# A change to a kernel

A Trainium2 kernel in raw Bass. Each change is traced through the code before it is run; then its result is given, and at the end why.

## The inputs

The reference program's inputs, by name, type and shape:

~~~text
L0_attn_x: float32 [1, 2048, 128]
L0_attn_Wq: float32 [128, 1024]
L0_attn_bq: float32 [1024]
L0_attn_Wk: float32 [128, 1024]
L0_attn_bk: float32 [1024]
L0_attn_Wv: float32 [128, 1024]
L0_attn_bv: float32 [1024]
L0_attn_Wo: float32 [1024, 128]
L0_attn_bo: float32 [128]
L0_ffn_gate_w: float32 [128, 8]
L0_ffn_w1: float32 [8, 128, 512]
L0_ffn_b1: float32 [8, 512]
L0_ffn_w2: float32 [8, 512, 128]
L0_ffn_b2: float32 [8, 128]
~~~

## The kernel

This version passes the check below. Parts that the changes do not touch are left out, as marked.

~~~python
import math
from contextlib import ExitStack
import numpy as np
import concourse.bass as bass
from concourse import mybir
ALU = mybir.AluOpType
ACT = mybir.ActivationFunctionType
F32 = mybir.dt.float32
F32R = mybir.dt.float32r
U32 = mybir.dt.uint32
P = 128
T, D = 2048, 128
H, DH = 16, 64
HD = H * DH
E, F = 8, 512
EPS = 1e-5
DEN_MIN = 1e-6
NC = T // P
SC = 4
NS = NC // SC
ST = SC * P
NP = H // 2
VW = DH + 1
CS = 2 * VW
GH = 4
NG = H // GH
FB = F // P
EJ = 2
QK_JOBS = 2 * NP
KN_JOBS = 2 * SC
BIG_JOBS = QK_JOBS + KN_JOBS
V_JOBS = 2 * SC
GROUPS = SC * NG
FRONT = []
# ... lines 35 to 41 left out
KT_DONE = NP
OT_AT, WO_AT, YT_AT, GATE_AT = ("qk", 2), ("qk", 4), ("qk", 11), ("qk", 14)
NORM_AFTER, YLOW_AFTER = 2, 5
def j_of(k):
    return sum(kind != "v" for kind, _ in FRONT[:k + 1])
STEPS = EJ * NS
def moe_block(nc, x, Wq, bq, Wk, bk, Wv, bv, Wo, bo, gate_w, w1, b1, w2, b2,
              c_rot, c_mask, c_ident, c_iota, out):
    with ExitStack() as ctx:
        def sb(name, shape, dt=F32):
            return ctx.enter_context(nc.sbuf_tensor(name, shape, dt))
        def sem(name):
            return ctx.enter_context(nc.semaphore(name))
        ps = ctx.enter_context(nc.psum_tensor("ps", [P, 8, 512], F32))
# ... lines 56 to 63 left out
        bcols = sb("bcols", [P, 2 * NP + E * FB])
# ... lines 65 to 69 left out
        ident = sb("ident", [P, P])
# ... lines 71 to 73 left out
        st6 = sb("st6", [P, NC, 6])
        rstd = sb("rstd", [P, NC + SC])
        veps = sb("veps", [P, NC])
        xh = sb("xh", [P, SC, D])
        xT_hi = sb("xT_hi", [P, ST], F32R)
        xT_lo = sb("xT_lo", [P, ST], F32R)
        qT = sb("qT", [P, NP, ST])
        kT = sb("kT", [P, NP, ST])
        kn = sb("kn", [P, SC, HD])
        w_in = [kn[:, k, :] for k in range(3)]
        vb = sb("vb", [P, 2, HD // 2])
        vcs = sb("vcs", [P, SC, H, 2, VW])
        cs4 = sb("cs4", [P, 2, SC])
        am = sb("am", [P, 2, 2, 2 * P])
        state = sb("state", [P, NP, CS])
        tc = sb("tc", [P, 2, 2, GH // 2, VW])
        tcs = sb("tcs", [P, 2, H, VW])
        rden = sb("rden", [P, 2, H])
# ... lines 92 to 102 left out
        yTall = sb("yTall", [P, 2, T], F32R)
# ... lines 104 to 108 left out
        holder = sb("holder", [P, 1])
        gap = sb("gap", [P, SC])
        th = sb("th", [P, SC])
        wts = sb("wts", [P, 2, SC])
        hot = sb("hot", [P, SC, E])
        comb = sb("comb", [P, SC, E])
        comb_all = sb("comb_all", [P, NC, E])
        combT = sb("combT", [E, SC, P])
        w1_in = sb("w1_in", [P, EJ, F])
        w1_hi = w_hi[0][:].rearrange("p (j f) -> p j f", j=EJ)
        w1_lo = w_lo[0][:].rearrange("p (j f) -> p j f", j=EJ)
        b1_now = sb("b1_now", [P, EJ * FB])
        w2_sb = sb("w2_sb", [P, EJ, FB, D])
        hT = qT[:].rearrange("p (a b) t -> p a b t", a=2)
        acc = x_sb
        x_in = [sem(f"x_in{k}") for k in range(NS)]
        c_in = sem("c_in")
        wl_in = [sem(f"wl_in{k}") for k in range(3)]
        brow_in = sem("brow_in")
        memsets = sem("memsets")
        bT_ps = sem("bT_ps")
        bT_ok = sem("bT_ok")
# ... lines 131 to 153 left out
        v_rot = sem("v_rot")
# ... lines 155 to 158 left out
        o_ps = sem("o_ps")
        tc_ok = sem("tc_ok")
        tcs_ok = sem("tcs_ok")
        st_ok = sem("st_ok")
# ... lines 163 to 174 left out
        yT_all = sem("yT_all")
# ... lines 176 to 178 left out
        comb_ok = sem("comb_ok")
        cT_ps = sem("cT_ps")
        cT_ok = sem("cT_ok")
        b2_ps = sem("b2_ps")
        acc0_ok = sem("acc0_ok")
        w1_load = [sem(f"w1_load{j}") for j in range(EJ)]
        w2_load = [sem(f"w2_load{j}") for j in range(EJ)]
        w1hi_ok = sem("w1hi_ok")
        w1lo_ok = sem("w1lo_ok")
        b1_ok = sem("b1_ok")
        h_ps = sem("h_ps")
        h_ok = sem("h_ok")
        y_ps = sem("y_ps")
        y_ok = sem("y_ok")
        stored = sem("stored")
        block = ctx.enter_context(nc.Block())
        f32 = lambda ap: ap.bitcast(F32)
        @block.sync
        def _(sp):
            xv = x.rearrange("a (c p) d -> p (a c) d", p=P)
            sp.dma_start(x_sb[:, 0:SC, :], xv[:, 0:SC, :]).then_inc(x_in[0], 16)
            sp.dma_start(w_in[1], Wk).then_inc(wl_in[1], 16)
            sp.dma_start(w_in[0], Wq).then_inc(wl_in[0], 16)
            sp.dma_start(w_in[2], Wv).then_inc(wl_in[2], 16)
            for k in range(1, NS):
                sp.dma_start(x_sb[:, k * SC:(k + 1) * SC, :], xv[:, k * SC:(k + 1) * SC, :]).then_inc(x_in[k], 16)
            sp.dma_start(wo_sb[:], Wo.rearrange("(b p) n -> p b n", p=P)).then_inc(c_in, 16)
            for j in range(EJ):
                sp.dma_start(w1_in[:, j, :], w1[j]).then_inc(w1_load[j], 16)
                sp.dma_start(w2_sb[:, j, :, :], w2[j].rearrange("(b p) d -> p b d", p=P)).then_inc(w2_load[j], 16)
            with sp.Fori(1, E // EJ) as i:
                for j in range(EJ):
                    sp.wait_ge(w1hi_ok, i * EJ + (j + 1 - EJ))
                    sp.wait_ge(w1lo_ok, i * EJ + (j + 1 - EJ))
                    sp.dma_start(w1_in[:, j, :], w1[bass.ds(i * EJ + j, 1), :, :].rearrange("e d f -> d (e f)")
                                 ).then_inc(w1_load[j], 16)
                    sp.wait_ge(y_ps, i * STEPS + (j + 1 - EJ) * NS)
                    sp.dma_start(w2_sb[:, j, :, :], w2[bass.ds(i * EJ + j, 1), :, :].rearrange("e (b p) d -> p (e b) d", p=P)
                                 ).then_inc(w2_load[j], 16)
            ov = out.rearrange("a (c p) d -> p (a c) d", p=P)
            for k in range(NS):
                sp.wait_ge(y_ok, E * NS - NS + k + 1)
                sp.dma_start(ov[:, k * SC:(k + 1) * SC, :], acc[:, k * SC:(k + 1) * SC, :]).then_inc(stored, 16)
            sp.wait_ge(stored, 16 * NS)
        @block.gpsimd
        def _(pool):
            pool.memset(neg_half[:], -0.5).then_inc(memsets, 1)
            pool.memset(state[:], 0.0).then_inc(memsets, 1)
            pool.memset(x_sb[:, NC:, :], 0.0).then_inc(memsets, 1)
            pool.memset(mv[:, NC:, :], 0.0).then_inc(memsets, 1)
            pool.memset(rstd[:, NC:], 0.0).then_inc(memsets, 1)
            pool.wait_ge(memsets, 5)
            for k in range(NS):
                pool.wait_ge(var1, k + 1)
                pool.tensor_tensor(rstd[:, k * SC:(k + 1) * SC], veps[:, k * SC:(k + 1) * SC],
                                   neg_half[:, 0:SC], ALU.pow).then_inc(rstd1_ok, 1)
            def normalise(i, c):
                pool.wait_ge(rden_ok, i * SC + c + 1)
                if c >= 2:
                    pool.wait_ge(oT_ps, i * 2 * SC + 2 * (c - 1))
                pool.tensor_tensor(on[:, c % 2, :, :], tcs[:, c % 2, :, 0:DH],
                                   rden[:, c % 2, :, None].broadcast_to([P, H, DH]), ALU.mult
                                   ).then_inc(on_ok, 1)
            def tail(i):
                pool.wait_ge(var2, i + 1)
                pool.tensor_tensor(rstd2[:], veps2[:], neg_half[:, 0:SC], ALU.pow).then_inc(rstd2_ok, 1)
                pool.wait_ge(yThi_ok, i + 1)
                pool.tensor_copy(yTall[:, 0, bass.ds(i * ST, ST)], f32(yT_hi[:])).then_inc(yT_all, 1)
                pool.wait_ge(yTlo_ok, i + 1)
                pool.tensor_copy(yTall[:, 1, bass.ds(i * ST, ST)], f32(yT_lo[:])).then_inc(yT_all, 1)
            for c in range(SC):
                normalise(0, c)
            with pool.Fori(1, NS) as i:
                tail(i - 1)
                for c in range(SC):
                    if c < 2:
                        pool.wait_ge(oT_ps, (i - 1) * 2 * SC + 2 * (c + SC - 1))
                    normalise(i, c)
            tail(NS - 1)
        @block.scalar
        def _(act):
            act.dma_start(brows[0:NP, :], bq.rearrange("(r p) -> r p", p=P)).then_inc(brow_in, 16)
            act.dma_start(brows[NP:2 * NP, :], bk.rearrange("(r p) -> r p", p=P)).then_inc(brow_in, 16)
            act.dma_start(brows[2 * NP:, :], b1.rearrange("e (b p) -> (e b) p", p=P)).then_inc(brow_in, 16)
            act.dma_start(ident[:], c_ident).then_inc(brow_in, 16)
            act.dma_start(rot[:], c_rot.rearrange("p (a c) -> p a c", a=2)).then_inc(c_in, 16)
            act.dma_start(mask[:], c_mask).then_inc(c_in, 16)
            act.dma_start(bv_all[:], bv.rearrange("(a n) -> a n", a=1).broadcast_to([P, HD])).then_inc(c_in, 16)
            act.dma_start(bo_all[:], bo.rearrange("(a n) -> a n", a=1).broadcast_to([P, D])).then_inc(c_in, 16)
            act.dma_start(gate_sb[:], gate_w).then_inc(c_in, 16)
            act.dma_start(b2_sb[:], b2).then_inc(c_in, 16)
            act.dma_start(iota[:], c_iota).then_inc(c_in, 16)
            act.wait_ge(memsets, 1)
            act.activation(warm[:], neg_half[:, 0:1], ACT.Gelu)
            for k in (1, 0, 2):
                act.wait_ge(wl_in[k], 16)
                act.activation(w_hi[k][:], w_in[k], ACT.Copy).then_inc(whi_ok, 1)
                if k == 1:
                    act.wait_ge(bT_ps, 1)
                    act.activation(bcols[:], ps[:, 7, 0:2 * NP + E * FB], ACT.Copy).then_inc(bT_ok, 1)
                    act.wait_ge(xT_ps, 1)
                    act.activation(xT_hi[:], ps[:, 6, :], ACT.Copy).then_inc(xThi_ok, 1)
            act.wait_ge(c_in, 16 * 8)
            act.activation(gate_hi[:], gate_sb[:], ACT.Copy).then_inc(whi_ok, 1)
            act.wait_ge(bT_ok, 1)
            def turn_out(i, c):
                for half in range(2):
                    act.wait_ge(oT_ps, i * 2 * SC + 2 * c + half + 1)
                    act.activation(oT[:, c % 2, half * 4:half * 4 + 4, :],
                                   ps[:, 6 + half, :].rearrange("p (a b) -> p a b", b=P), ACT.Copy
                                   ).then_inc(oT_ok, 1)
            def front(i, tail):
                for k, (kind, j) in enumerate(FRONT):
                    if kind == "qk":
                        dst = (kT if j < NP else qT)[:, j % NP, :]
                        col = (NP if j < NP else 0) + j % NP
                        act.wait_ge(big_ps, i * BIG_JOBS + j_of(k))
                        act.activation(dst, ps[:, (j_of(k) - 1) % 4, :], ACT.Relu, bias=bcols[:, col:col + 1]
                                       ).then_inc(big_ok, 1)
                    if kind == "kn":
                        act.wait_ge(big_ps, i * BIG_JOBS + j_of(k))
                        act.activation(kn[:, j // 2, (j % 2) * 512:(j % 2) * 512 + 512], ps[:, (j_of(k) - 1) % 4, :],
                                       ACT.Copy).then_inc(big_ok, 1)
                    if tail and (kind, j) == OT_AT:
                        turn_out(i - 1, SC - 1)
                    if tail and (kind, j) == YT_AT:
                        act.wait_ge(yT_ps, i)
                        act.activation(yT_hi[:], ps[:, 6, :], ACT.Copy).then_inc(yThi_ok, 1)
            def x_turned(i):
                act.wait_ge(xT_ps, i + 1)
                act.activation(xT_hi[:], ps[:, 6, :], ACT.Copy).then_inc(xThi_ok, 1)
            def comb_turned(i):
                act.wait_ge(cT_ps, i + 1)
                act.activation(combT[:], ps[0:E, 7, :].rearrange("p (a b) -> p a b", b=P), ACT.Copy).then_inc(cT_ok, 1)
            def attention(i, tail):
                for n in range(GROUPS):
                    c, g = n // NG, n % NG
                    act.wait_ge(o_ps, i * GROUPS + n + 1)
                    if n >= 2:
                        act.wait_ge(tcs_ok, i * GROUPS + n - 1)
                    act.activation(tc[:, n % 2, :, :, :],
                                   ps[:, 2 + 2 * (n % 2):4 + 2 * (n % 2), 0:2 * CS]
                                   .rearrange("p a (b s v) -> p a b s v", b=2, s=2)[:, :, :, 0, :],
                                   ACT.Copy, scale=cs4[:, 0, c:c + 1]).then_inc(tc_ok, 1)
                    if tail and n == 1:
                        act.wait_ge(gap_ok, i)
                        act.activation(th[:], gap[:], ACT.Tanh, scale=0.5).then_inc(th_ok, 1)
                    if tail and n == 3:
                        comb_turned(i - 1)
                    if g == 2 and c >= 1:
                        turn_out(i, c - 1)
                    if n == GROUPS - 2:
                        x_turned(i + 1)
            front(0, False)
            attention(0, False)
            with act.Fori(1, NS) as i:
                front(i, True)
                attention(i, True)
            turn_out(NS - 1, SC - 1)
            act.wait_ge(yT_ps, NS)
            act.activation(yT_hi[:], ps[:, 6, :], ACT.Copy).then_inc(yThi_ok, 1)
            act.wait_ge(gap_ok, NS)
            act.activation(th[:], gap[:], ACT.Tanh, scale=0.5).then_inc(th_ok, 1)
            comb_turned(NS - 1)
            with act.Fori(0, E // EJ) as i:
                act.activation(b1_now[:], bcols[:, bass.ds(i * EJ * FB + 2 * NP, EJ * FB)], ACT.Copy).then_inc(b1_ok, 1)
                act.wait_ge(b1_ok, i + 1)
                for j in range(EJ):
                    act.wait_ge(w1_load[j], i * 16 + 16)
                    act.activation(w1_hi[:, j, :], w1_in[:, j, :], ACT.Copy).then_inc(w1hi_ok, 1)
                for n in range(STEPS):
                    j = n // NS
                    if n >= 2:
                        act.wait_ge(y_ps, i * STEPS + n - 1)
                    for b in range(FB):
                        act.wait_ge(h_ps, (i * STEPS + n) * FB + b + 1)
                        bank = (n * FB + b) % 4
                        act.activation(hT[:, n % 2, b, :], ps[:, bank, :], ACT.Gelu,
                                       bias=b1_now[:, j * FB + b:j * FB + b + 1]).then_inc(h_ok, 1)
                act.wait_ge(h_ok, i * STEPS * FB + STEPS * FB)
        @block.vector
        def _(dve):
            def norm1_stats(k):
                dve.wait_ge(x_in[k], 16)
                for c in range(k * SC, (k + 1) * SC):
                    last = dve.bn_stats(st6[:, c, :], x_sb[:, c, :])
# ... lines 365 to 372 left out
            def normed(i):
                for c in range(SC):
                    dve.tensor_scalar(xh[:, c, :], x_sb[:, bass.ds(i * SC + c, 1), :].rearrange("p a d -> p (a d)"),
                                      mv[:, bass.ds(i * SC + c, 1), 0], rstd[:, bass.ds(i * SC + c, 1)],
                                      ALU.subtract, ALU.mult).then_inc(xh_ok, 1)
            def low_half(k, count):
                dve.wait_ge(whi_ok, count)
                dve.tensor_tensor(w_lo[k][:], w_in[k], f32(w_hi[k][:]), ALU.subtract).then_inc(wlo_ok, 1)
            def angles(i):
                dve.tensor_copy(cs4[:], rot[:, :, bass.ds(i * SC, SC)]).then_inc(cs_ok, 1)
            def x_low(i):
                dve.wait_ge(xThi_ok, i + 1)
                dve.tensor_tensor(xT_lo[:], ps[:, 6, :], f32(xT_hi[:]), ALU.subtract).then_inc(xTlo_ok, 1)
            def ones_columns(i):
                dve.wait_ge(cs_ok, i + 1)
# ... lines 388 to 430 left out
            def residual(i, c):
                dve.wait_ge(wo_ps, i * SC + c + 1)
                dve.tensor_tensor(x2[:, c, :], ps[:, 7, 0:D], x2[:, c, :], ALU.add).then_inc(x2_ok, 1)
# ... lines 434 to 447 left out
            def normed2(i):
                dve.wait_ge(rstd2_ok, i + 1)
                for c in range(SC):
                    last = dve.tensor_scalar(yh[:, c, :], x2[:, c, :], mv2[:, c, 0:1], rstd2[:, c:c + 1],
                                             ALU.subtract, ALU.mult)
                last.then_inc(yh_ok, 1)
            def y_low(i):
                dve.wait_ge(yThi_ok, i + 1)
                dve.tensor_tensor(yT_lo[:], ps[:, 6, :], f32(yT_hi[:]), ALU.subtract).then_inc(yTlo_ok, 1)
            def best_two(i):
# ... lines 458 to 464 left out
                dve.wait_ge(top_ok, i + 1)
                dve.tensor_tensor(gap[:], top[:, :, 0], top[:, :, 1], ALU.subtract).then_inc(gap_ok, 1)
                for c in range(SC):
                    last = dve.max_index(idx[:, c, :], top[:, c, :], lg[:, c, :])
# ... lines 469 to 471 left out
            def combine(i):
                dve.wait_ge(th_ok, i + 1)
                dve.tensor_scalar(wts[:, 0, :], th[:], 0.5, 0.5, ALU.mult, ALU.add)
                dve.tensor_scalar(wts[:, 1, :], th[:], -0.5, 0.5, ALU.mult, ALU.add).then_inc(wts_ok, 1)
                dve.wait_ge(wts_ok, i + 1)
                for c in range(SC):
                    dve.tensor_scalar(hot[:, c, :], iota[:], idxf[:, c, 1:2], wts[:, 1, c:c + 1],
                                      ALU.is_equal, ALU.mult)
                    last = dve.tensor_scalar(comb[:, c, :], iota[:], idxf[:, c, 0:1], wts[:, 0, c:c + 1],
                                             ALU.is_equal, ALU.mult)
                last.then_inc(hot_ok, 1)
                dve.wait_ge(hot_ok, i + 1)
                dve.tensor_tensor(comb[:], comb[:], hot[:], ALU.add).then_inc(comb_ok, 1)
                dve.wait_ge(comb_ok, i + 1)
                dve.tensor_copy(comb_all[:, bass.ds(i * SC, SC), :], comb[:])
            def open_sum(i):
                dve.wait_ge(b2_ps, i + 1)
                dve.tensor_tensor(acc[:, bass.ds(i * SC, SC), :], ps[:, 6, :].rearrange("p (c d) -> p c d", d=D),
                                  x2[:], ALU.add).then_inc(acc0_ok, 1)
            def open_residual(i):
                dve.tensor_tensor(x2[:], x_sb[:, bass.ds(i * SC, SC), :],
                                  bo_all[:, None, :].broadcast_to([P, SC, D]), ALU.add).then_inc(x2_open, 1)
            def attention(i, tail):
                for n in range(GROUPS + 1):
                    if n == GROUPS:
                        x_low(i + 1)
                    if tail and n == 6:
                        open_sum(i - 1)
                        dve.wait_ge(acc0_ok, i)
                    if n < GROUPS:
                        masked(i, n)
                    if n >= 1:
                        taken(i, n - 1)
                    if tail and n == 1:
                        best_two(i - 1)
                    if tail and n == 3:
                        combine(i - 1)
                    if not tail and 1 <= n < NS:
                        norm1_stats(n)
                    if n == 7:
                        open_residual(i)
                    if n == 2 * NG:
                        if not tail:
                            dve.wait_ge(rstd1_ok, NS)
                        normed(i + 1)
                    if n % NG == 1 and n > 2 * NG:
                        if n // NG == 2:
                            dve.wait_ge(x2_open, i + 1)
                        residual(i, n // NG - 2)
                residual(i, SC - 2)
# ... lines 522 to 528 left out
            dve.wait_ge(whi_ok, 4)
            dve.tensor_tensor(gate_lo[:], gate_sb[:], f32(gate_hi[:]), ALU.subtract).then_inc(wlo_ok, 1)
            angles(0)
            ones_columns(0)
# ... lines 533 to 541 left out
                    if m == NORM_AFTER:
                        norm2(i - 1)
                        normed2(i - 1)
                    if m == YLOW_AFTER:
                        y_low(i - 1)
                attention(i, True)
            norm2(NS - 1)
            normed2(NS - 1)
            y_low(NS - 1)
            best_two(NS - 1)
            combine(NS - 1)
            open_sum(NS - 1)
            dve.wait_ge(acc0_ok, NS)
            with dve.Fori(0, E // EJ) as i:
                for j in range(EJ):
                    dve.wait_ge(w1hi_ok, i * EJ + j + 1)
                    dve.tensor_tensor(w1_lo[:, j, :], w1_in[:, j, :], f32(w1_hi[:, j, :]), ALU.subtract
                                      ).then_inc(w1lo_ok, 1)
                for n in range(STEPS):
                    j, s = n // NS, n % NS
                    dve.wait_ge(y_ps, i * STEPS + n + 1)
                    for c in range(SC):
                        k = s * SC + c
                        last = dve.scalar_tensor_tensor(
                            out=acc[:, k, :], in0=ps[:, 6 + n % 2, c * D:(c + 1) * D],
                            scalar=comb_all[:, k, bass.ds(i * EJ + j, 1)], in1=acc[:, k, :],
                            op0=ALU.mult, op1=ALU.add)
                    last.then_inc(y_ok, 1)
        @block.tensor
        def _(pe):
            mm = pe.matmul
            def split3(o, a, b, part_a, part_b):
                mm(o, part_a(a[0]), part_b(b[0]), start=True, stop=False)
                mm(o, part_a(a[0]), part_b(b[1]), start=False, stop=False)
                return mm(o, part_a(a[1]), part_b(b[0]), start=False, stop=True)
            def turn_x(i):
# ... lines 578 to 580 left out
                last.then_inc(xT_ps, 1)
            def front(i, tail):
                pe.wait_ge(xThi_ok, i + 1)
                pe.wait_ge(xTlo_ok, i + 1)
                for k, (kind, j) in enumerate(FRONT):
                    if kind == "v":
                        if not tail and j == 0:
                            pe.wait_ge(whi_ok, 4)
                            pe.wait_ge(wlo_ok, 4)
                        if tail and j == 0:
                            pe.wait_ge(tcs_ok, i * GROUPS)
                        if j >= 2:
                            pe.wait_ge(v_add, i * V_JOBS + j - 1)
                        c, half = j // 2, j % 2
                        split3(ps[:, 4 + j % 2, :], (xT_hi, xT_lo), (w_hi[2], w_lo[2]),
                               lambda t: t[:, c * P:(c + 1) * P], lambda t: t[:, half * 512:half * 512 + 512]
                               ).then_inc(v_ps, 1)
                        continue
                    if j_of(k) > 4:
                        pe.wait_ge(big_ok, i * BIG_JOBS + j_of(k) - 4)
                    bank = ps[:, (j_of(k) - 1) % 4, :]
                    if kind == "qk":
                        if not tail and j == 0:
                            pe.wait_ge(bT_ok, 1)
                        if not tail and j % NP == 0:
                            pe.wait_ge(whi_ok, 1 + j // NP)
                            pe.wait_ge(wlo_ok, 1 + j // NP)
                        w, b = 1 if j < NP else 0, j % NP
                        split3(bank, (w_hi[w], w_lo[w]), (xT_hi, xT_lo),
                               lambda t: t[:, b * P:(b + 1) * P], lambda t: t[:]).then_inc(big_ps, 1)
                    else:
                        if j == 0:
                            pe.wait_ge(big_ok, i * BIG_JOBS + KT_DONE)
                        for q in range(4):
                            last = pe.transpose(bank[:, q * P:(q + 1) * P],
                                                kT[:, (j % 2) * 4 + q, j // 2 * P:(j // 2 + 1) * P], ident[:])
                        last.then_inc(big_ps, 1)
                    if tail and (kind, j) == OT_AT:
                        turn_out(i - 1, SC - 1)
                    if tail and (kind, j) == WO_AT:
                        project(i - 1, SC - 1)
                    if tail and (kind, j) == YT_AT:
                        turn_y(i - 1)
                    if tail and (kind, j) == GATE_AT:
                        gate(i - 1)
                pe.wait_ge(big_ok, i * BIG_JOBS + BIG_JOBS)
# ... lines 627 to 666 left out
            def turn_out(i, c):
                pe.wait_ge(on_ok, i * SC + c + 1)
                for half in range(2):
                    if half == 1 and c >= 1:
                        pe.wait_ge(x2_ok, i * SC + c)
                    for q in range(4):
                        pr = half * 4 + q
                        last = pe.transpose(ps[:, 6 + half, q * P:(q + 1) * P],
                                            on[:, c % 2, 2 * pr:2 * pr + 2, :].rearrange("p h d -> p (h d)"),
                                            ident[:])
                    last.then_inc(oT_ps, 1)
            def project(i, c):
                pe.wait_ge(oT_ok, i * 2 * SC + 2 * c + 2)
                for pr in range(NP):
                    last = mm(ps[:, 7, 0:D], oT[:, c % 2, pr, :], wo_sb[:, pr, :], start=(pr == 0), stop=(pr == NP - 1))
                last.then_inc(wo_ps, 1)
            def turn_y(i):
                pe.wait_ge(yh_ok, i + 1)
                for c in range(SC):
                    last = pe.transpose(ps[:, 6, c * P:(c + 1) * P], yh[:, c, :], ident[:])
                last.then_inc(yT_ps, 1)
# ... lines 688 to 694 left out
            def turn_comb(i):
                pe.wait_ge(comb_ok, i + 1)
                for c in range(SC):
                    last = pe.transpose(ps[0:E, 7, c * P:(c + 1) * P], comb[:, c, :], ident[:])
                last.then_inc(cT_ps, 1)
            def biases(i):
                pe.wait_ge(cT_ok, i + 1)
                for c in range(SC):
                    last = mm(ps[:, 6, c * D:(c + 1) * D], combT[:, c, :], b2_sb[:], start=True, stop=True)
                last.then_inc(b2_ps, 1)
            def attention(i, tail):
                for n in range(GROUPS + 1):
                    if n < GROUPS:
                        scores(i, n)
                    if n >= 1:
                        outputs(i, n - 1)
                    if tail and n == 4:
                        turn_comb(i - 1)
                    if tail and n == 5:
                        biases(i - 1)
                    if n % NG == 2 and n >= NG:
                        if n // NG == 1 and tail:
                            pe.wait_ge(acc0_ok, i)
                        turn_out(i, n // NG - 1)
                    if n % NG == 0 and n >= 2 * NG:
                        project(i, n // NG - 2)
                    if n == GROUPS - 1:
                        pe.wait_ge(oT_ok, i * 2 * SC + 2 * (SC - 1))
                        turn_x(i + 1)
# ... lines 724 to 726 left out
            turn_x(0)
            front(0, False)
            attention(0, False)
            with pe.Fori(1, NS) as i:
                front(i, True)
                attention(i, True)
            pe.wait_ge(xThi_ok, NS + 1)
            pe.wait_ge(xTlo_ok, NS + 1)
            turn_out(NS - 1, SC - 1)
            project(NS - 1, SC - 1)
            turn_y(NS - 1)
            gate(NS - 1)
            turn_comb(NS - 1)
            biases(NS - 1)
            pe.wait_ge(acc0_ok, NS)
            pe.wait_ge(yT_all, 2 * NS)
            with pe.Fori(0, E // EJ) as i:
                def hidden(n):
                    j, s = n // NS, n % NS
                    if s == 0:
                        pe.wait_ge(w1lo_ok, i * EJ + j + 1)
                        pe.wait_ge(w1hi_ok, i * EJ + j + 1)
                    for b in range(FB):
                        k = n * FB + b
                        if k >= 4:
                            pe.wait_ge(h_ok, i * STEPS * FB + k - 3)
                        split3(ps[:, k % 4, :], (w1_hi, w1_lo), (0, 1),
                               lambda t: t[:, j, b * P:(b + 1) * P], lambda t: yTall[:, t, s * ST:(s + 1) * ST]
                               ).then_inc(h_ps, 1)
                def down(n):
                    j = n // NS
                    pe.wait_ge(h_ok, (i * STEPS + n + 1) * FB)
                    if n % NS == 0:
                        pe.wait_ge(w2_load[j], i * 16 + 16)
                    if n >= 2:
                        pe.wait_ge(y_ok, i * STEPS + n - 1)
                    for c in range(SC):
                        for b in range(FB):
                            last = mm(ps[:, 6 + n % 2, c * D:(c + 1) * D], hT[:, n % 2, b, c * P:(c + 1) * P],
                                      w2_sb[:, j, b, :], start=(b == 0), stop=(b == FB - 1))
                    last.then_inc(y_ps, 1)
                for n in range(STEPS + 1):
                    if n < STEPS:
                        hidden(n)
                    if n >= 1:
                        down(n - 1)
                pe.wait_ge(y_ok, i * STEPS + STEPS)
_INS = ["L0_attn_x", "L0_attn_Wq", "L0_attn_bq", "L0_attn_Wk", "L0_attn_bk", "L0_attn_Wv", "L0_attn_bv",
        "L0_attn_Wo", "L0_attn_bo", "L0_ffn_gate_w", "L0_ffn_w1", "L0_ffn_b1", "L0_ffn_w2", "L0_ffn_b2"]
def shape_constants():
    angles = np.float32(math.pi / (2.0 * T)) * np.arange(T, dtype=np.float32)
    rot = np.stack([np.cos(angles), np.sin(angles)]).astype(np.float32)
    rot = np.ascontiguousarray(rot.reshape(2, NC, P).transpose(2, 0, 1).reshape(P, 2 * NC))
    mask = np.tile(np.triu(np.ones((P, P), np.float32)), (1, 2))
    iota = np.tile(np.arange(E, dtype=np.float32), (P, 1))
    return {"c_rot": rot, "c_mask": mask, "c_ident": np.eye(P, dtype=np.float32), "c_iota": iota}
def kernel(**inputs):
    import concourse.bacc as bacc
    from concourse.bass_utils import run_bass_kernel_spmd
    nc = bacc.Bacc("TRN2", target_bir_lowering=False, num_devices=1)
    arrays = {f"in_{name}": np.ascontiguousarray(inputs[name]) for name in _INS}
    arrays.update(shape_constants())
    args = [nc.dram_tensor(n, a.shape, mybir.dt.from_np(a.dtype), kind="ExternalInput").ap()
            for n, a in arrays.items()]
    out = nc.dram_tensor("out", (1, T, D), F32, kind="ExternalOutput").ap()
    moe_block(nc, *args, out)
    r = run_bass_kernel_spmd(nc, [arrays], core_ids=[0])
    return r.results[0]["out"]
~~~

## The check

Each version is built for the chip and then run in the instruction-level simulator with its race detector on. The run must end, and the outputs must be finite and agree with the reference within bounds. A version can fail by a data race, a semaphore race, a deadlock, NaN or inf, wrong values, a read of memory that it has not written, or a refusal by the build. The simulator fills memory that was never written with NaN and refuses most reads of bytes that still belong to an earlier tile.

## Change 1, to the kernel above

~~~diff
--- before.py
+++ after.py
@@ -45,8 +45,11 @@
 def j_of(k):
     return sum(kind != "v" for kind, _ in FRONT[:k + 1])
 STEPS = EJ * NS
+AHEAD = 3
+def step(n):
+    return n % STEPS // NS, n % NS
 def moe_block(nc, x, Wq, bq, Wk, bk, Wv, bv, Wo, bo, gate_w, w1, b1, w2, b2,
-              c_rot, c_mask, c_ident, c_iota, out):
+              c_rot, c_mask, c_ident, c_iota, out, rows):
     with ExitStack() as ctx:
         def sb(name, shape, dt=F32):
             return ctx.enter_context(nc.sbuf_tensor(name, shape, dt))
@@ -77,12 +80,9 @@
         xh = sb("xh", [P, SC, D])
         xT_hi = sb("xT_hi", [P, ST], F32R)
         xT_lo = sb("xT_lo", [P, ST], F32R)
-        qT = sb("qT", [P, NP, ST])
-        kT = sb("kT", [P, NP, ST])
-        kn = sb("kn", [P, SC, HD])
-        w_in = [kn[:, k, :] for k in range(3)]
-        vb = sb("vb", [P, 2, HD // 2])
-        vcs = sb("vcs", [P, SC, H, 2, VW])
+        attn = ExitStack()
+        def sb_attn(name, shape):
+            return attn.enter_context(nc.sbuf_tensor(name, shape, F32))
         cs4 = sb("cs4", [P, 2, SC])
         am = sb("am", [P, 2, 2, 2 * P])
         state = sb("state", [P, NP, CS])
@@ -112,15 +112,28 @@
         wts = sb("wts", [P, 2, SC])
         hot = sb("hot", [P, SC, E])
         comb = sb("comb", [P, SC, E])
-        comb_all = sb("comb_all", [P, NC, E])
         combT = sb("combT", [E, SC, P])
         w1_in = sb("w1_in", [P, EJ, F])
         w1_hi = w_hi[0][:].rearrange("p (j f) -> p j f", j=EJ)
         w1_lo = w_lo[0][:].rearrange("p (j f) -> p j f", j=EJ)
         b1_now = sb("b1_now", [P, EJ * FB])
-        w2_sb = sb("w2_sb", [P, EJ, FB, D])
-        hT = qT[:].rearrange("p (a b) t -> p a b t", a=2)
+        w2_in = sb("w2_in", [P, EJ, FB, D])
         acc = x_sb
+        qT = sb_attn("qT", [P, NP, ST])
+        kT = sb_attn("kT", [P, NP, ST])
+        kn = sb_attn("kn", [P, SC, HD])
+        w_in = [kn[:, k, :] for k in range(3)]
+        vb = sb_attn("vb", [P, 2, HD // 2])
+        vcs = sb_attn("vcs", [P, SC, H, 2, VW])
+        attn.close()
+        hT = sb("hT", [P, FB, ST])
+        hT_hi = sb("hT_hi", [P, 2, FB, ST], F32R)
+        hT_lo = sb("hT_lo", [P, 2, FB, ST], F32R)
+        w2_hi = sb("w2_hi", [P, EJ, FB, D], F32R)
+        w2_lo = sb("w2_lo", [P, EJ, FB, D], F32R)
+        comb_row = sb("comb_row", [P, EJ, T])
+        part = sb("part", [P, 2, ST])
+        accT = sb("accT", [P, T])
         x_in = [sem(f"x_in{k}") for k in range(NS)]
         c_in = sem("c_in")
         wl_in = [sem(f"wl_in{k}") for k in range(3)]
@@ -183,13 +196,25 @@
         acc0_ok = sem("acc0_ok")
         w1_load = [sem(f"w1_load{j}") for j in range(EJ)]
         w2_load = [sem(f"w2_load{j}") for j in range(EJ)]
+        comb_out = sem("comb_out")
+        comb_early = sem("comb_early")
+        comb_load = [sem(f"comb_load{j}") for j in range(EJ)]
+        w2hi_ok = sem("w2hi_ok")
+        w2lo_ok = sem("w2lo_ok")
         w1hi_ok = sem("w1hi_ok")
         w1lo_ok = sem("w1lo_ok")
         b1_ok = sem("b1_ok")
         h_ps = sem("h_ps")
         h_ok = sem("h_ok")
+        hhi_ok = sem("hhi_ok")
+        hlo_ok = sem("hlo_ok")
         y_ps = sem("y_ps")
-        y_ok = sem("y_ok")
+        part_ok = sem("part_ok")
+        accT_zero = sem("accT_zero")
+        accT_ok = sem("accT_ok")
+        accT_end = sem("accT_end")
+        back_ps = sem("back_ps")
+        out_ok = sem("out_ok")
         stored = sem("stored")
         block = ctx.enter_context(nc.Block())
         f32 = lambda ap: ap.bitcast(F32)
@@ -205,19 +230,32 @@
             sp.dma_start(wo_sb[:], Wo.rearrange("(b p) n -> p b n", p=P)).then_inc(c_in, 16)
             for j in range(EJ):
                 sp.dma_start(w1_in[:, j, :], w1[j]).then_inc(w1_load[j], 16)
-                sp.dma_start(w2_sb[:, j, :, :], w2[j].rearrange("(b p) d -> p b d", p=P)).then_inc(w2_load[j], 16)
+                sp.dma_start(w2_in[:, j, :, :], w2[j].rearrange("(b p) d -> p b d", p=P)).then_inc(w2_load[j], 16)
+            with sp.Fori(0, NS) as i:
+                sp.wait_ge(cT_ok, i + 1)
+                sp.dma_start(rows[:, bass.ds(i * ST, ST)], combT[:].rearrange("e c p -> e (c p)")
+                             ).then_inc(comb_out, 16)
+            sp.wait_ge(comb_out, 16 * NS)
+            for j in range(EJ):
+                sp.dma_start(comb_row[:, j, (NS - 1) * ST:], rows[j:j + 1, (NS - 1) * ST:].broadcast_to([P, ST])
+                             ).then_inc(comb_load[j], 16)
             with sp.Fori(1, E // EJ) as i:
                 for j in range(EJ):
                     sp.wait_ge(w1hi_ok, i * EJ + (j + 1 - EJ))
                     sp.wait_ge(w1lo_ok, i * EJ + (j + 1 - EJ))
                     sp.dma_start(w1_in[:, j, :], w1[bass.ds(i * EJ + j, 1), :, :].rearrange("e d f -> d (e f)")
                                  ).then_inc(w1_load[j], 16)
-                    sp.wait_ge(y_ps, i * STEPS + (j + 1 - EJ) * NS)
-                    sp.dma_start(w2_sb[:, j, :, :], w2[bass.ds(i * EJ + j, 1), :, :].rearrange("e (b p) d -> p (e b) d", p=P)
+                    sp.wait_ge(w2hi_ok, i * EJ + (j + 1 - EJ))
+                    sp.wait_ge(w2lo_ok, i * EJ + (j + 1 - EJ))
+                    sp.dma_start(w2_in[:, j, :, :], w2[bass.ds(i * EJ + j, 1), :, :].rearrange("e (b p) d -> p (e b) d", p=P)
                                  ).then_inc(w2_load[j], 16)
+                for j in range(EJ):
+                    sp.wait_ge(part_ok, i * STEPS + (j + 1 - EJ) * NS)
+                    sp.dma_start(comb_row[:, j, :], rows[bass.ds(i * EJ + j, 1), :].broadcast_to([P, T])
+                                 ).then_inc(comb_load[j], 16)
             ov = out.rearrange("a (c p) d -> p (a c) d", p=P)
             for k in range(NS):
-                sp.wait_ge(y_ok, E * NS - NS + k + 1)
+                sp.wait_ge(out_ok, k + 1)
                 sp.dma_start(ov[:, k * SC:(k + 1) * SC, :], acc[:, k * SC:(k + 1) * SC, :]).then_inc(stored, 16)
             sp.wait_ge(stored, 16 * NS)
         @block.gpsimd
@@ -254,7 +292,27 @@
                     if c < 2:
                         pool.wait_ge(oT_ps, (i - 1) * 2 * SC + 2 * (c + SC - 1))
                     normalise(i, c)
+            pool.wait_ge(o_ps, NS * GROUPS)
+            pool.memset(accT[:], 0.0).then_inc(accT_zero, 1)
+            pool.wait_ge(comb_out, 16 * (NS - 1))
+            pool.wait_ge(v_rot, NS * V_JOBS)
+            for j in range(EJ):
+                pool.dma_start(comb_row[:, j, 0:(NS - 1) * ST], rows[j:j + 1, 0:(NS - 1) * ST]
+                               .broadcast_to([P, (NS - 1) * ST])).then_inc(comb_early, 16)
             tail(NS - 1)
+            def add(i, n):
+                s = step(n)[1]
+                pool.wait_ge(part_ok, i * STEPS + n + 1)
+                pool.tensor_tensor(accT[:, s * ST:(s + 1) * ST], accT[:, s * ST:(s + 1) * ST],
+                                   part[:, n % 2, :], ALU.add).then_inc(accT_ok, 1)
+            pool.wait_ge(accT_zero, 1)
+            for n in range(AHEAD - 1):
+                add(0, n)
+            with pool.Fori(0, E // EJ - 1) as i:
+                for m in range(STEPS):
+                    add(i, m + AHEAD - 1)
+            for n in range(AHEAD - 1, NS):
+                add(E // EJ - 1, n)
         @block.scalar
         def _(act):
             act.dma_start(brows[0:NP, :], bq.rearrange("(r p) -> r p", p=P)).then_inc(brow_in, 16)
@@ -307,8 +365,10 @@
             def x_turned(i):
                 act.wait_ge(xT_ps, i + 1)
                 act.activation(xT_hi[:], ps[:, 6, :], ACT.Copy).then_inc(xThi_ok, 1)
-            def comb_turned(i):
+            def comb_turned(i, first=False):
                 act.wait_ge(cT_ps, i + 1)
+                if not first:
+                    act.wait_ge(comb_out, i * 16)
                 act.activation(combT[:], ps[0:E, 7, :].rearrange("p (a b) -> p a b", b=P), ACT.Copy).then_inc(cT_ok, 1)
             def attention(i, tail):
                 for n in range(GROUPS):
@@ -334,28 +394,48 @@
             with act.Fori(1, NS) as i:
                 front(i, True)
                 attention(i, True)
+            def w1_high(i, j):
+                act.wait_ge(w1_load[j], i * 16 + 16)
+                act.activation(b1_now[:, j * FB:(j + 1) * FB],
+                               bcols[:, bass.ds((i * EJ + j) * FB + 2 * NP, FB)], ACT.Copy).then_inc(b1_ok, 1)
+                act.activation(w1_hi[:, j, :], w1_in[:, j, :], ACT.Copy).then_inc(w1hi_ok, 1)
+            def w2_high(i, j):
+                act.wait_ge(w2_load[j], i * 16 + 16)
+                act.activation(w2_hi[:, j, :, :], w2_in[:, j, :, :], ACT.Copy).then_inc(w2hi_ok, 1)
+            def hidden(i, n):
+                j = step(n)[0]
+                if n % NS == 0:
+                    act.wait_ge(b1_ok, i * EJ + n // NS + 1)
+                for b in range(FB):
+                    act.wait_ge(h_ps, (i * STEPS + n) * FB + b + 1)
+                    if n > 0:
+                        act.wait_ge(hlo_ok, (i * STEPS + n - 1) * FB + b + 1)
+                    act.activation(hT[:, b, :], ps[:, b, :], ACT.Gelu,
+                                   bias=b1_now[:, j * FB + b:j * FB + b + 1]).then_inc(h_ok, 1)
+            act.wait_ge(o_ps, NS * GROUPS)
+            w1_high(0, 0)
+            w2_high(0, 0)
+            hidden(0, 0)
             turn_out(NS - 1, SC - 1)
+            w1_high(0, 1)
+            hidden(0, 1)
             act.wait_ge(yT_ps, NS)
             act.activation(yT_hi[:], ps[:, 6, :], ACT.Copy).then_inc(yThi_ok, 1)
+            w2_high(0, 1)
+            hidden(0, 2)
             act.wait_ge(gap_ok, NS)
             act.activation(th[:], gap[:], ACT.Tanh, scale=0.5).then_inc(th_ok, 1)
             comb_turned(NS - 1)
-            with act.Fori(0, E // EJ) as i:
-                act.activation(b1_now[:], bcols[:, bass.ds(i * EJ * FB + 2 * NP, EJ * FB)], ACT.Copy).then_inc(b1_ok, 1)
-                act.wait_ge(b1_ok, i + 1)
-                for j in range(EJ):
-                    act.wait_ge(w1_load[j], i * 16 + 16)
-                    act.activation(w1_hi[:, j, :], w1_in[:, j, :], ACT.Copy).then_inc(w1hi_ok, 1)
-                for n in range(STEPS):
-                    j = n // NS
-                    if n >= 2:
-                        act.wait_ge(y_ps, i * STEPS + n - 1)
-                    for b in range(FB):
-                        act.wait_ge(h_ps, (i * STEPS + n) * FB + b + 1)
-                        bank = (n * FB + b) % 4
-                        act.activation(hT[:, n % 2, b, :], ps[:, bank, :], ACT.Gelu,
-                                       bias=b1_now[:, j * FB + b:j * FB + b + 1]).then_inc(h_ok, 1)
-                act.wait_ge(h_ok, i * STEPS * FB + STEPS * FB)
+            with act.Fori(0, E // EJ - 1) as i:
+                for m in range(STEPS):
+                    hidden(i, m + AHEAD)
+                    if m % NS == 1:
+                        w1_high(i + 1, m // NS)
+                    if m % NS == 2:
+                        act.wait_ge(y_ps, i * STEPS + (m // NS + 1) * NS)
+                        w2_high(i + 1, m // NS)
+            for n in range(AHEAD, STEPS):
+                hidden(E // EJ - 1, n)
         @block.vector
         def _(dve):
             def norm1_stats(k):
@@ -482,8 +562,6 @@
                 last.then_inc(hot_ok, 1)
                 dve.wait_ge(hot_ok, i + 1)
                 dve.tensor_tensor(comb[:], comb[:], hot[:], ALU.add).then_inc(comb_ok, 1)
-                dve.wait_ge(comb_ok, i + 1)
-                dve.tensor_copy(comb_all[:, bass.ds(i * SC, SC), :], comb[:])
             def open_sum(i):
                 dve.wait_ge(b2_ps, i + 1)
                 dve.tensor_tensor(acc[:, bass.ds(i * SC, SC), :], ps[:, 6, :].rearrange("p (c d) -> p c d", d=D),
@@ -545,28 +623,83 @@
                     if m == YLOW_AFTER:
                         y_low(i - 1)
                 attention(i, True)
+            def w1_low(i, j):
+                dve.wait_ge(w1hi_ok, i * EJ + j + 1)
+                dve.tensor_tensor(w1_lo[:, j, :], w1_in[:, j, :], f32(w1_hi[:, j, :]), ALU.subtract
+                                  ).then_inc(w1lo_ok, 1)
+            def w2_low(i, j):
+                dve.wait_ge(w2hi_ok, i * EJ + j + 1)
+                dve.tensor_tensor(w2_lo[:, j, :, :], w2_in[:, j, :, :], f32(w2_hi[:, j, :, :]), ALU.subtract
+                                  ).then_inc(w2lo_ok, 1)
+            def halves(i, n):
+                if n >= 2:
+                    dve.wait_ge(y_ps, i * STEPS + n - 1)
+                def low(b):
+                    dve.wait_ge(hhi_ok, (i * STEPS + n) * FB + b + 1)
+                    dve.tensor_tensor(hT_lo[:, n % 2, b, :], hT[:, b, :], f32(hT_hi[:, n % 2, b, :]), ALU.subtract
+                                      ).then_inc(hlo_ok, 1)
+                for b in range(FB):
+                    dve.wait_ge(h_ok, (i * STEPS + n) * FB + b + 1)
+                    dve.tensor_copy(hT_hi[:, n % 2, b, :], hT[:, b, :]).then_inc(hhi_ok, 1)
+                    if b:
+                        low(b - 1)
+                low(FB - 1)
+            def weigh(i, n, last=False):
+                j, s = step(n)
+                dve.wait_ge(y_ps, i * STEPS + n + 1)
+                if n >= 2 and not last:
+                    dve.wait_ge(accT_ok, i * STEPS + n - 1)
+                if last and s >= 2:
+                    dve.wait_ge(accT_end, s - 1)
+                if s == 0:
+                    dve.wait_ge(comb_load[j], (i + n // STEPS) * 16 + 16)
+                dve.tensor_tensor(part[:, n % 2, :], ps[:, 4 + n % 2, :], comb_row[:, j, s * ST:(s + 1) * ST],
+                                  ALU.mult).then_inc(part_ok, 1)
+            def add_last(k):
+                dve.wait_ge(accT_ok, E * NS - NS)
+                dve.wait_ge(part_ok, E * NS - NS + k + 1)
+                dve.tensor_tensor(accT[:, k * ST:(k + 1) * ST], accT[:, k * ST:(k + 1) * ST],
+                                  part[:, k % 2, :], ALU.add).then_inc(accT_end, 1)
+            def store(k):
+                dve.wait_ge(back_ps, k + 1)
+                dve.tensor_tensor(acc[:, k * SC:(k + 1) * SC, :], ps[:, 6 + k % 2, :].rearrange("p (c d) -> p c d", d=D),
+                                  acc[:, k * SC:(k + 1) * SC, :], ALU.add).then_inc(out_ok, 1)
+            dve.wait_ge(o_ps, NS * GROUPS)
+            w1_low(0, 0)
+            w2_low(0, 0)
+            halves(0, 0)
+            w1_low(0, 1)
             norm2(NS - 1)
             normed2(NS - 1)
+            halves(0, 1)
             y_low(NS - 1)
+            w2_low(0, 1)
+            dve.wait_ge(comb_early, 16 * EJ)
+            halves(0, 2)
+            weigh(0, 0)
             best_two(NS - 1)
+            weigh(0, 1)
             combine(NS - 1)
             open_sum(NS - 1)
-            dve.wait_ge(acc0_ok, NS)
-            with dve.Fori(0, E // EJ) as i:
-                for j in range(EJ):
-                    dve.wait_ge(w1hi_ok, i * EJ + j + 1)
-                    dve.tensor_tensor(w1_lo[:, j, :], w1_in[:, j, :], f32(w1_hi[:, j, :]), ALU.subtract
-                                      ).then_inc(w1lo_ok, 1)
-                for n in range(STEPS):
-                    j, s = n // NS, n % NS
-                    dve.wait_ge(y_ps, i * STEPS + n + 1)
-                    for c in range(SC):
-                        k = s * SC + c
-                        last = dve.scalar_tensor_tensor(
-                            out=acc[:, k, :], in0=ps[:, 6 + n % 2, c * D:(c + 1) * D],
-                            scalar=comb_all[:, k, bass.ds(i * EJ + j, 1)], in1=acc[:, k, :],
-                            op0=ALU.mult, op1=ALU.add)
-                    last.then_inc(y_ok, 1)
+            with dve.Fori(0, E // EJ - 1) as i:
+                for m in range(STEPS):
+                    halves(i, m + AHEAD)
+                    weigh(i, m + AHEAD - 1)
+                    if m % NS == 1:
+                        w1_low(i + 1, m // NS)
+                    if m % NS == 2:
+                        w2_low(i + 1, m // NS)
+            for n in range(AHEAD - 1, STEPS):
+                if n + 1 < STEPS:
+                    halves(E // EJ - 1, n + 1)
+                if n > NS:
+                    add_last(n - NS - 1)
+                weigh(E // EJ - 1, n, n >= NS + 2)
+                if n > NS + 1:
+                    store(n - NS - 2)
+            add_last(NS - 1)
+            store(NS - 2)
+            store(NS - 1)
         @block.tensor
         def _(pe):
             mm = pe.matmul
@@ -730,47 +863,69 @@
             with pe.Fori(1, NS) as i:
                 front(i, True)
                 attention(i, True)
+            def hidden(i, n):
+                j, s = step(n)
+                if s == 0:
+                    pe.wait_ge(w1hi_ok, i * EJ + n // NS + 1)
+                    pe.wait_ge(w1lo_ok, i * EJ + n // NS + 1)
+                for b in range(FB):
+                    if n > 0:
+                        pe.wait_ge(h_ok, (i * STEPS + n - 1) * FB + b + 1)
+                    split3(ps[:, b, :], (w1_hi, w1_lo), (0, 1),
+                           lambda t: t[:, j, b * P:(b + 1) * P], lambda t: yTall[:, t, s * ST:(s + 1) * ST]
+                           ).then_inc(h_ps, 1)
+            def down(i, n):
+                j, s = step(n)
+                if s == 0:
+                    pe.wait_ge(w2hi_ok, i * EJ + n // NS + 1)
+                    pe.wait_ge(w2lo_ok, i * EJ + n // NS + 1)
+                if n >= 2:
+                    pe.wait_ge(part_ok, i * STEPS + n - 1)
+                o = ps[:, 4 + n % 2, :]
+                for b in range(FB):
+                    pe.wait_ge(hlo_ok, (i * STEPS + n) * FB + b + 1)
+                    mm(o, w2_hi[:, j, b, :], hT_hi[:, n % 2, b, :], start=(b == 0), stop=False)
+                    mm(o, w2_hi[:, j, b, :], hT_lo[:, n % 2, b, :], start=False, stop=False)
+                    last = mm(o, w2_lo[:, j, b, :], hT_hi[:, n % 2, b, :], start=False, stop=(b == FB - 1))
+                last.then_inc(y_ps, 1)
+            def turn_back(k):
+                if k >= 2:
+                    pe.wait_ge(out_ok, k - 1)
+                pe.wait_ge(accT_end, k + 1)
+                for c in range(SC):
+                    last = pe.transpose(ps[:, 6 + k % 2, c * D:(c + 1) * D],
+                                        accT[:, k * ST + c * P:k * ST + (c + 1) * P], ident[:])
+                last.then_inc(back_ps, 1)
+            pe.wait_ge(tcs_ok, NS * GROUPS)
+            pe.wait_ge(st_ok, NS * GROUPS)
+            pe.wait_ge(yT_all, 2 * (NS - 1))
+            hidden(0, 0)
             pe.wait_ge(xThi_ok, NS + 1)
             pe.wait_ge(xTlo_ok, NS + 1)
             turn_out(NS - 1, SC - 1)
+            hidden(0, 1)
             project(NS - 1, SC - 1)
+            down(0, 0)
             turn_y(NS - 1)
+            hidden(0, 2)
             gate(NS - 1)
+            down(0, 1)
             turn_comb(NS - 1)
             biases(NS - 1)
+            pe.wait_ge(yT_all, 2 * NS)
+            with pe.Fori(0, E // EJ - 1) as i:
+                for m in range(STEPS):
+                    hidden(i, m + AHEAD)
+                    down(i, m + AHEAD - 1)
             pe.wait_ge(acc0_ok, NS)
-            pe.wait_ge(yT_all, 2 * NS)
-            with pe.Fori(0, E // EJ) as i:
-                def hidden(n):
-                    j, s = n // NS, n % NS
-                    if s == 0:
-                        pe.wait_ge(w1lo_ok, i * EJ + j + 1)
-                        pe.wait_ge(w1hi_ok, i * EJ + j + 1)
-                    for b in range(FB):
-                        k = n * FB + b
-                        if k >= 4:
-                            pe.wait_ge(h_ok, i * STEPS * FB + k - 3)
-                        split3(ps[:, k % 4, :], (w1_hi, w1_lo), (0, 1),
-                               lambda t: t[:, j, b * P:(b + 1) * P], lambda t: yTall[:, t, s * ST:(s + 1) * ST]
-                               ).then_inc(h_ps, 1)
-                def down(n):
-                    j = n // NS
-                    pe.wait_ge(h_ok, (i * STEPS + n + 1) * FB)
-                    if n % NS == 0:
-                        pe.wait_ge(w2_load[j], i * 16 + 16)
-                    if n >= 2:
-                        pe.wait_ge(y_ok, i * STEPS + n - 1)
-                    for c in range(SC):
-                        for b in range(FB):
-                            last = mm(ps[:, 6 + n % 2, c * D:(c + 1) * D], hT[:, n % 2, b, c * P:(c + 1) * P],
-                                      w2_sb[:, j, b, :], start=(b == 0), stop=(b == FB - 1))
-                    last.then_inc(y_ps, 1)
-                for n in range(STEPS + 1):
-                    if n < STEPS:
-                        hidden(n)
-                    if n >= 1:
-                        down(n - 1)
-                pe.wait_ge(y_ok, i * STEPS + STEPS)
+            for n in range(AHEAD - 1, STEPS):
+                if n + 1 < STEPS:
+                    hidden(E // EJ - 1, n + 1)
+                down(E // EJ - 1, n)
+                if n > NS + 1:
+                    turn_back(n - NS - 2)
+            turn_back(NS - 2)
+            turn_back(NS - 1)
 _INS = ["L0_attn_x", "L0_attn_Wq", "L0_attn_bq", "L0_attn_Wk", "L0_attn_bk", "L0_attn_Wv", "L0_attn_bv",
         "L0_attn_Wo", "L0_attn_bo", "L0_ffn_gate_w", "L0_ffn_w1", "L0_ffn_b1", "L0_ffn_w2", "L0_ffn_b2"]
 def shape_constants():
@@ -789,6 +944,7 @@
     args = [nc.dram_tensor(n, a.shape, mybir.dt.from_np(a.dtype), kind="ExternalInput").ap()
             for n, a in arrays.items()]
     out = nc.dram_tensor("out", (1, T, D), F32, kind="ExternalOutput").ap()
-    moe_block(nc, *args, out)
+    rows = nc.dram_tensor("rows", (E, T), F32).ap()
+    moe_block(nc, *args, out, rows)
     r = run_bass_kernel_spmd(nc, [arrays], core_ids=[0])
     return r.results[0]["out"]
~~~

### Trace

1. The diff in order.
 - `AHEAD = 3`, `step(n)`, and a new argument `rows`, a DRAM tensor (E, T).
 - `qT, kT, kn, vb, vcs` move to an `attn` stack that is closed. `hT, hT_hi, hT_lo, w2_hi, w2_lo, comb_row, part, accT` are allocated after it. `comb_all` goes, and `w2_sb` becomes `w2_in`.
 - New semaphores: `comb_out, comb_early, comb_load[j], w2hi_ok, w2lo_ok, hhi_ok, hlo_ok, part_ok, accT_*, back_ps, out_ok`. `y_ok` goes.
 - SP stores `combT` to `rows`, loads the late columns of `comb_row`, then reloads weights and whole rows.
 - Pool clears `accT`, loads the early columns of `comb_row`, and adds `part` into `accT`.
 - ACT splits w1 and w2, and `hidden` fills `hT` from banks 0-3.
 - DVE gets `halves`, `weigh`, `add_last`, `store`, interleaved with the last chunk's norm, gate and combine work.
 - PE gets `hidden`, `down` (banks 4, 5) and `turn_back` (banks 6, 7).

2. Overlay sizes per partition. Old: qT 16384, kT 16384, kn 16384, vb 4096, vcs 4*16*2*65*4 = 33280, total 86528. New: hT 8192, hT_hi 16384, hT_lo 16384, w2_hi 4096, w2_lo 4096, comb_row 16384, part 4096, accT 8192, total 77824. If the closed stack's space is reused from its start, the new set fits inside the old. hT lies on qT, hT_hi on qT and kT, hT_lo on kT and kn chunks 0 and 1, w2_hi on kn chunk 2, w2_lo on kn chunk 3, comb_row on vb and early vcs, part and accT on vcs chunks 0 to 2 at most.

3. Can a new writer hit a live attention buffer? ACT waits `o_ps` at NS*GROUPS = 64 before `w2_high(0, 0)`, and kn chunk 2 belongs to groups before the last chunk. `hT` is written only after `h_ps`, which PE raises after `tcs_ok` 64 and `st_ok` 64. Pool clears `accT` after `o_ps` 64, and its DMA also waits `v_rot` 32. `w2_lo` on kn chunk 3 is written by DVE after `taken` for the last group; the bodies of `outputs` and `taken` are left out, so their exact reads cannot be checked. Nothing printed shows a fault.

4. Round trip of `combT`. SP trip i waits `cT_ok` i+1, then adds 16 to `comb_out`. ACT's `comb_turned(i)` waits `comb_out` i*16 before overwriting `combT`: 0, 16, 32, 48. The fourth store cannot issue before `cT_ok` 4, which ACT raises only after seeing 48. Thus Pool's wait for 16*(NS-1) = 48 is met by the first three stores alone. The Trainium skill's DMA page says that a shared count with several DMAs in flight can mislead; here only one is in flight at a time. Closed.

5. Prologue on PE and ACT. PE `hidden(0, 0)` needs `yT_all` 6, given by Pool's `tail(2)` in its loop, and `w1hi_ok`, `w1lo_ok` 1, given by `w1_high(0, 0)` and `w1_low(0, 0)`. ACT `hidden(0, 0)` needs `b1_ok` 1 and `h_ps` 1 to 4. DVE `halves(0, 0)` takes `h_ok` 1 to 4 and raises `hlo_ok` to 4. PE then turns out chunk 3, ACT copies it and runs `w1_high(0, 1)`, which frees DVE's `w1_low(0, 1)`. PE `hidden(0, 1)` needs `h_ok` 1 to 4. `project` lets `wo_ps` reach 16, which the last residual needs; where that call sits for the last chunk is in omitted lines. `down(0, 0)` needs `w2hi_ok`, `w2lo_ok` 1 and `hlo_ok` 4. All of these are reachable.

6. DVE goes on: `halves(0, 1)`, `y_low(3)`, `w2_low(0, 1)`, `dve.wait_ge(comb_early, 16 * EJ)`. That wait is for 32, from Pool's two DMAs, which needed `comb_out` 48, `v_rot` and `o_ps`. `comb_out` 48 needs `comb_turned(2)`, done in ACT's attention(3) at n == 3. Reachable. `halves(0, 2)` then waits `y_ps` 1 and `h_ok` 9 to 12. PE issues `hidden(0, 2)` after `turn_y(3)`, whose `yh` comes from `normed2(3)`, and Pool's `tail(3)` raises `rstd2_ok`. Still no block.

7. DVE now reaches `weigh(0, 0)`. `step(0)` gives j = 0, s = 0. `y_ps` 1 is present. The next lines are `if s == 0:` and `dve.wait_ge(comb_load[j], (i + n // STEPS) * 16 + 16)`, so it waits for `comb_load[0]` ≥ 16. Who can supply that 16 now? Pool's early loads increment `comb_early`, not `comb_load`. The only increments of `comb_load[0]` are SP's late-column DMA and the reloads in SP's later loop.

8. Following the supplier: SP's late load sits behind `sp.wait_ge(comb_out, 16 * NS)`, that is 64. The fourth store needs `cT_ok` 4. ACT raises it in `comb_turned(3)`, after `act.wait_ge(cT_ps, 4)`. PE raises `cT_ps` to 4 in `turn_comb(3)`, after `pe.wait_ge(comb_ok, 4)`. The fourth `comb_ok` is raised in DVE's `combine(3)`. In DVE's list the order is `weigh(0, 0)`, `best_two(NS - 1)`, `weigh(0, 1)`, `combine(NS - 1)`. DVE is a strict in-order queue, as the skill states, so `combine(3)` cannot pass the blocked wait. ACT's `gap_ok` 4 wait also hangs, since `best_two(3)` is behind it.

9. Could `comb_load[0]` hold 16 from earlier, or could the reload run ahead? Both reload sites are after the `comb_out` 64 wait in SP's order, and no other line names that semaphore. The late columns 1536 to 2047 are first needed at s = 3, in `weigh(0, 3)`, but the wait stands at s = 0. The cycle DVE → SP → ACT → PE → DVE has no other entry.

10. Steady state, briefly. At m = 1 ACT rewrites w1 slot 0 after `hidden(i, 4)`, whose `h_ps` waits cover PE's last read at n = 3; at m = 5 slot 1 follows `hidden(i, 8)`. `w2_high` at m = 2 waits `y_ps` i*8+4, and at m = 6 i*8+8. `halves(n)` waits for `down(n-2)`, and `down(n)` for `part_ok` n-1. `part` slot n%2 waits `accT_ok` n-1. `accT` is cleared before the adds by `accT_zero`. These hold.

11. Operand rules. Pool's `tensor_tensor` and `memset` touch only SBUF. `weigh` and `store` each read one PSUM input plus one SBUF input and write 4-byte SBUF data. Each output in `hidden` and `down` is 512 fp32, one bank. No refusal is visible.

12. Weighing: the overlay leaves some uncertainty where bodies are omitted, but no fault is shown there. The closed cycle through `weigh(0, 0)` holds on every schedule, with all of its waits and increments printed. The forecast is a run that stops with DVE, SP, ACT and PE waiting on each other.

Verdict before the run: it deadlocks (chance of passing: 2 in 100).

### Result

The version deadlocked.

~~~text
DeadlockException: Deadlock detected!
simulate(): machine quiescent with 44 timeline(s) still parked — deadlock:
  core 0 I-1814: parked on SemWait { wait: SyncWait { sync_type: semaphore, id: 171, ant_name: Some("comb_load0"), wait_mode: sem_ge_imm, wait_value: Some(16), wait_reg: None }, receive_overhead_ns: 7 }
  core 0 I-245: parked on SemWait { wait: SyncWait { sync_type: semaphore, id: 183, ant_name: Some("part_ok"), wait_mode: sem_ge_imm, wait_value: Some(1), wait_reg: None }, receive_overhead_ns: 35 }
[cut]
~~~

## Trying a fix

Steps 7 to 9 found it: `comb_load0`, wait value 16, is `weigh(0, 0)`; `part_ok` 1 fits Pool's `add(0, 0)` behind it. The message is cut. The first group needs this wait at `n == NS - 1`; later groups, reloaded whole, need it at `s == 0`.

~~~diff
--- before.py
+++ after.py
@@ -652,5 +652,5 @@
                 if last and s >= 2:
                     dve.wait_ge(accT_end, s - 1)
-                if s == 0:
+                if n == NS - 1 or (s == 0 and n > 0):
                     dve.wait_ge(comb_load[j], (i + n // STEPS) * 16 + 16)
                 dve.tensor_tensor(part[:, n % 2, :], ps[:, 4 + n % 2, :], comb_row[:, j, s * ST:(s + 1) * ST],
~~~

`comb_early` covers columns 0 to 1535, so `weigh(0, 0)` and `weigh(0, 1)` can precede `combine(3)`. The late load is awaited at `n == 3`, before `part_ok` 4 releases the reload, so its 16 is never mixed with the next. Later rows keep the wait at n = 4 and 8. The counts 28 for `accT_ok` and 32 for `part_ok` agree. The remaining risk is a hidden race in the overlay, where bodies are left out. Chance of passing: 86 in 100.

The patched version passed the check.

The run confirms that the cycle is gone and that the rounds behind it end with agreeing values; the patched version was not run on a chip. The patch cures the fault. "The first group needs this wait at `n == NS - 1`" holds for slot 0 only: slot 1 first reads late columns at n = 7, yet waits at n = 4, earlier than needed. The change's early `weigh` calls stay.

## Why change 1 failed

A wait cannot be met by work behind it on the same queue. The rule comes from the code, with the Trainium skill's page "PSUM — Partial Sum Buffer", which states that VectorE's queue is strict FIFO; by that rule a chip would hang too; not run.

Before the change DVE read its weights from `comb_all`, which it filled itself at the end of `combine`, and the weighing loop began only after the last `combine`. No weight came back through a store and a load, so no such wait could stand ahead of its own supplier.

The trace in hindsight. The forecast was right. Steps 7 and 8 decided it. The recounts agree: overlay 86528 bytes against 77824, `v_rot` 32, `comb_early` 32, late columns 1536 to 2047. Step 3 rested on the left-out bodies of `outputs` and `taken`; step 5 left open the place of the last residual call. In the failing run DVE got only as far as `weigh(0, 0)`. The later rounds of step 10 were reached by the patched version, which passed and keeps the step's lines on the `w1`, `w2` and `part` slots.

To carry over. When early work of the next phase is interleaved ahead of the last work of the previous one on an engine's queue, follow each new wait back to the increments that bring it to its count and check that no link of that chain stands later on the same queue. If a buffer is filled in two parts under two semaphores, check that each wait stands before the first read of its own part, and behind any work on the same queue that its supplier needs.
